# A change to a kernel

A Trainium2 kernel in raw Bass. Each change is traced through the code before it is run; then its result is given, and at the end why.

## The inputs

From the reference program:

~~~python
kernel_name = 'mk_conv_attn_hybrid_d2_conv_nchw512_r4_2ff3ba'
~~~

The reference program's inputs, by name, type and shape:

~~~text
x: float32 [16, 128, 32, 32]
L0_conv_width: float32 []
L0_conv_damp: float32 []
L1_attn_W_q: float32 [128, 128]
L1_attn_W_k: float32 [128, 128]
L1_attn_W_v: float32 [128, 128]
L1_attn_W_out: float32 [128, 128]
L1_ffn_gfc1_w: float32 [128, 128]
L1_ffn_gfc1_b: float32 [128]
L1_ffn_gfc2_w: float32 [8, 128]
L1_ffn_gfc2_b: float32 [8]
L1_ffn_W1: float32 [512, 128]
L1_ffn_b1: float32 [512]
L1_ffn_W2: float32 [128, 512]
L1_ffn_b2: float32 [128]
L1_ffn_ln_g: float32 [128]
L1_ffn_ln_b: float32 [128]
L1_ffn_tv_W1: float32 [8, 512, 128]
L1_ffn_tv_b1: float32 [8, 512]
L1_ffn_tv_W2: float32 [8, 128, 512]
L1_ffn_tv_b2: float32 [8, 128]
L1_ffn_tv_ln_g: float32 [8, 128]
L1_ffn_tv_ln_b: float32 [8, 128]
~~~

## The kernel

This version passes the check below. Parts that the changes do not touch are left out, as marked.

~~~python
from contextlib import ExitStack
import numpy as np
import concourse.bass as bass
from concourse import mybir
F32 = mybir.dt.float32
F16 = mybir.dt.float16
BF16 = mybir.dt.bfloat16
ALU = mybir.AluOpType
ACT = mybir.ActivationFunctionType
AX = mybir.AxisListType
B, C, T = 16, 128, 1024
P = 128
TILES = T // P
NT = B * TILES
HALF = 4
NHALF = NT // HALF
NH, DH = 8, 16
VW = DH + 1
NP = NH // 2
F, E = 512, 8
FC = F // P
# ... lines 22 to 26 left out
NG = B // GB
FI = P // E
FO = F // FI
DO = C // FI
BW = F * C // P
# ... lines 32 to 48 stand in the diff
                    ("hidden_2", 0), ("hidden_hi_2", 0), ("finish", 3)]
FFN_VECTOR_ORDER = [("copy_z", 0), ("stats", 2), ("hidden_lo_0", 1), ("hidden_lo_2", 1), ("add_up", 3),
                    ("mean_var", 2), ("add_eps", 2), ("hidden_hi_1", 0), ("copy_w2", 0), ("shift", 2),
                    ("hidden_hi_3", 0), ("hidden_lo_1", 0), ("hidden_lo_3", 0)]
FFN_GPSIMD_ORDER = [("rsqrt", 2), ("gain", 2)]
def before(stage, other):
    names = [name for name, _ in TENSOR_ORDER]
    skew = dict(TENSOR_ORDER)
    return skew[other] - skew[stage] + (0 if names.index(other) < names.index(stage) else 1)
_COLS = [("cas", P), ("ident", P), ("maskneg", P), ("blk", 2 * VW), ("delta", FI), ("delta2", FI),
         ("onehot", B), ("pos", 1), ("fmask", 1), ("nodc", 1), ("lncoef", P), ("mhalf", HALF)]
# ... lines 60 to 92 left out
def build(nc, d):
    top = ExitStack()
    with top:
        def sb(ctx, name, shape, dt=F32):
            return ctx.enter_context(nc.sbuf_tensor(name, shape, dt))
        def sem(name):
            return top.enter_context(nc.semaphore(name))
        kc = sb(top, "consts", [P, NCONST])
        identb = sb(top, "ident_bf16", [P, P], BF16)
        identh = sb(top, "ident_f16", [P, P], F16)
# ... lines 103 to 130 left out
        s_const = sem("const_loaded")
        s_scal = sem("scalars_loaded")
        s_wts = sem("square_weights_loaded")
        s_small = sem("small_weights_loaded")
        NSMALL = 16 * (1 + 8 + 2 + E)
        s_inv = sem("inverse_ready")
        s_wtr = sem("weights_turned")
        s_wtc = sem("turned_weights_copied")
        x_loaded = [sem(f"x_loaded_{i}") for i in range(2)]
        ones_set = sem("ones_set")
        t1_stored = [sem(f"t1_stored_{i}") for i in range(TILES // 2)]
        ln_done, g2_ready = sem("merged_ln_done"), sem("gate2_ready")
        s_base = sem("base_weights_loaded")
        s_bhi = sem("base_hi_ready")
        s_blo = sem("base_lo_ready")
        base_stored = sem("base_parts_stored")
        base_placed = sem("base_rows_placed")
        s_dch = sem("setup_vector_chain")
        s_ach = sem("setup_scalar_chain")
        s_pch = sem("setup_tensor_chain")
        s_gch = sem("setup_gpsimd_chain")
        early = ExitStack()
        with ExitStack() as su:
            xf = sb(early, "x_f32", [P, 2, HALF * P])
            pk = sb(early, "qk_parts", [P, 4, 2, NH, 4 * DH], F16)
            vp = sb(early, "v_parts", [P, 8, NH, 2 * DH + 1], F16)
            sone = sb(early, "state_ones", [P, NP, 2 * VW])
            yt = sb(early, "t1", [P, TILES, C])
# ... lines 159 to 162 left out
            bwh = sb(early, "base_ffn_hi", [P, 2, BW], F16)
            bwl = sb(early, "base_ffn_lo", [P, 2, BW], F16)
# ... lines 165 to 172 left out
            pa = su.enter_context(nc.psum_tensor("setup_psum", [P, 8, 512], F32))
            SQ = ["L1_attn_W_q", "L1_attn_W_k", "L1_attn_W_v", "L1_attn_W_out", "L1_ffn_gfc1_w"]
            with nc.Block() as block:
                @block.sync
                def _(sp):
                    sp.dma_start(kc[:, :], d["consts"]).then_inc(s_const, 16)
                    sp.dma_start(wid[:, :], d["L0_conv_width"].partition_broadcast(P)).then_inc(s_scal, 16)
                    sp.dma_start(dmp[:, :], d["L0_conv_damp"].partition_broadcast(P)).then_inc(s_scal, 16)
                    for i, name in enumerate(SQ):
                        sp.dma_start(wsq[:, i, :], d[name]).then_inc(s_wts, 16)
# ... lines 183 to 185 left out
                    for i, name in enumerate(("W1", "W2")):
                        flat = d["L1_ffn_" + name].rearrange("a b -> (a b)").rearrange("(p w) -> p w", p=P)
                        sp.dma_start(bw[:, i, :], flat).then_inc(s_base, 16)
# ... lines 189 to 241 left out
                def _(pool):
# ... lines 243 to 245 left out
                    for pair in range(TILES // 2):
                        nc.gpsimd.memset(yt[:, 2 * pair, 0:1], 0.0).then_inc(t1_stored[pair], 16)
                    nc.gpsimd.memset(sone[:, :, :], 1.0)
                    nc.gpsimd.memset(pk[:, :, :, :, :], 0.0)
                    nc.gpsimd.memset(vp[:, :, :, DH:DH + 1], VS).then_inc(ones_set, 1)
                @block.scalar
                def _(act):
# ... lines 253 to 255 left out
                    nc.scalar.activation(bwh[:, :, :], bw[:, :, :], ACT.Copy, scale=WS).then_inc(s_bhi, 1)
                @block.tensor
                def _(pe):
# ... lines 259 to 262 left out
                    for i in range(5):
                        last = nc.tensor.transpose(pa[:, 2 + i // 4, (i % 4) * 128:(i % 4) * 128 + 128], wsq[:, i, :],
                                                   ident)
                    last.then_inc(s_wtr, 1)
# ... lines 267 to 273 left out
        with early, ExitStack() as pa_:
            xh = sb(pa_, "x_hi", [P, 2, HALF * P], F16)
            xl = sb(pa_, "x_lo", [P, 2, HALF * P], F16)
            eq = sb(pa_, "exp_qk", [P, 4, 2 * C])
            rq = sb(pa_, "relu_qk", [P, 4, 2 * C])
            qk = sb(pa_, "qk_f32", [P, 4, 2 * C])
            qkT = sb(pa_, "qkT_parts", [P, 4, 2, NP, P], F16)
            ah = sb(pa_, "scores_hi", [P, 2, NH * P], F16)
            al = sb(pa_, "scores_lo", [P, 2, NH * P], F16)
            sm = sb(pa_, "state_f32", [P, 2, NP, 2 * VW])
            sp2 = sb(pa_, "state_parts", [P, 4, 2, NP, 2 * VW], F16)
            o_ = sb(pa_, "attn_out", [P, 2, C])
            oT = sb(pa_, "attn_outT", [P, 2, C])
            z_ = sb(pa_, "z", [P, 2, C])
            st = sb(pa_, "stats1", [P, 4, 16])
            st2 = sb(pa_, "stats2", [P, 4, 16])
            dn = sb(pa_, "denominators", [P, 2, 2, NH])
            gjunk = sb(pa_, "gate_hidden", [P, P])
# ... lines 292 to 298 stand in the diff
            p_m2 = pa_.enter_context(nc.psum_tensor("p_m2", [P, 512], F32))
# ... lines 300 to 315 stand in the diff
                    eng.wait_ge(s, value)
            def batch(stages, b, old=True, new=True):
                for slot in range(TILES):
                    for k, stage_ in stages:
                        t = slot - k
                        if t >= 0 and new:
                            stage_(b, t)
                        elif t < 0 and old:
                            stage_(b - 1, t + TILES)
            def run(eng, order, stages):
                stages = [(skew, stages[name]) for name, skew in order]
                batch(stages, 0, old=False)
                with eng.Fori(1, B) as b:
                    batch(stages, b)
                batch(stages, B, new=False)
            def cap(n):
                return min(n, NT) if isinstance(n, int) else n
# ... lines 333 to 361 stand in the diff
                        sp.dma_start(dst[0:E, :], d["L1_ffn_" + tvn]).then_inc(s_small, 16)
                        sp.dma_start(dst[E:E + 1, :], d["L1_ffn_" + base].unsqueeze(0)).then_inc(s_small, 16)
                    sp.dma_start(gf1b[:, :], d["L1_ffn_gfc1_b"].unsqueeze(1)).then_inc(s_small, 16)
                    sp.dma_start(gf2b[:, :], d["L1_ffn_gfc2_b"].unsqueeze(1)).then_inc(s_small, 16)
# ... lines 366 to 387 stand in the diff
                def _(pe):
                    mm = nc.tensor.matmul
                    banks = [{"conv": (bn1,), "out_project": (t1_ready,), "gate": (gate_ready,)},
                             {"turn_out": (oT_ready,), "turn_z": (zhi_ready, zlo_ready)}]
                    def bank_read(stage, n):
                        uses = [u for u in banks if stage in u][0]
                        order = [name for name, _ in TENSOR_ORDER if name in uses]
                        previous = order[order.index(stage) - 1]
                        assert TILES - dict(TENSOR_ORDER)[stage] - before(stage, previous) + 1 > 0
                        if isinstance(n, int):
# ... lines 398 to 403 left out
                    def conv(b, t):
                        n = TILES * b + t
                        hf, j = t // HALF, t % HALF
                        if j % 2 == 0:
                            pe.wait_ge(xh_ready, TILES // 2 * b + t // 2 + 1)
                            pe.wait_ge(xl_ready, TILES // 2 * b + t // 2 + 1)
# ... lines 410 to 414 left out
                    def project(b, t):
                        n = TILES * b + t
                        hf, j = t // HALF, t % HALF
                        if j % 2 == 0:
                            pe.wait_ge(xh_ready, TILES // 2 * b + t // 2 + 1)
                            pe.wait_ge(xl_ready, TILES // 2 * b + t // 2 + 1)
                        at_least(pe, exp_ready, n)
                        at_least(pe, relu_ready, n)
                        at_least(pe, vlo_ready, n)
# ... lines 424 to 426 left out
                        mm(p_in[:, :], xl[:, hf, cols], wh[:, C:4 * C], start=False, stop=True).then_inc(in_done, 1)
                    def state(b, t):
                        if t == TILES - 1:
# ... lines 430 to 436 stand in the diff
                            pe.wait_ge(ones_set, 1)
                        at_least(pe, sm_ready, (TILES - 1) * b + t)
                        for a in range(NP):
                            kk = pk[:, t % 4, 1, 2 * a:2 * a + 2, :].rearrange("p h c -> p (h c)")
                            mm(sbank[:, a, :], kk, vp[:, t, 2 * a:2 * a + 2, 0:VW],
                               start=(t == 0 and a == 0), stop=False, skip_group_check=True)
                            last = mm(sbank[:, a, :].rearrange("p (h w) -> p h w", w=VW)[:, :, 0:DH], kk,
# ... lines 444 to 464 stand in the diff
                            mm(bank, identb[:, :], maskb[:, :].unsqueeze(1).broadcast_to([P, NP, P]),
                               start=True, stop=False, skip_group_check=True)
                            for a in range(NP):
                                last = mm(bank[:, a * P:(a + 1) * P],
                                          qkT[r:r + 64, t % 4, 1, a, :], qkT[r:r + 64, t % 4, 0, a, :],
                                          start=False, stop=True, skip_group_check=True)
                            last.then_inc(sc_done[eo], 1)
                        return stage_
                    def values(b, t):
# ... lines 474 to 478 left out
                        if t:
                            pe.wait_ge(sp_ready, (TILES - 1) * b + t)
                        for h in range(NH):
# ... lines 482 to 487 left out
                            last = mm(num[:, h, :], lo, vp[:, t, h, 0:VW], start=False, stop=True,
                                      skip_group_check=True)
                        if t:
                            for a in range(NP):
                                for part in range(2):
                                    last = mm(p_o[:, 2 * VW * a:2 * VW * (a + 1)], qkT[:, t % 4, 0, a, :],
                                              sp2[:, (t - 1) % 4, part, a, :], start=False, stop=True,
                                              skip_group_check=True)
                        last.then_inc(av_done, 1)
                    def turn_out(b, t):
# ... lines 498 to 511 left out
                    def turn_z(b, t):
                        n = TILES * b + t
                        pe.wait_ge(z_ready, n + 1)
                        bank_read("turn_z", n)
                        nc.tensor.transpose(p_m2[:, P:2 * P], z_[:, t % 2, :], ident).then_inc(zt_done, 1)
                    def gate(b, t):
                        n = TILES * b + t
                        pe.wait_ge(zhi_ready, n + 1)
                        pe.wait_ge(zlo_ready, n + 1)
                        bank_read("gate", n)
                        g = p_m1[:, P:2 * P]
                        hi, lo = zh[:, bass.ds(n * P, P)], zl[:, bass.ds(n * P, P)]
                        mm(g, gfh[:, :], hi, start=True, stop=False)
# ... lines 525 to 531 stand in the diff
                    pe.wait_ge(exp_ready, NT)
                    pe.wait_ge(relu_ready, NT)
                    pe.wait_ge(vlo_ready, NT)
                    pe.wait_ge(s_small, NSMALL)
# ... lines 536 to 540 left out
                def _(act):
                    def split_x(b, t):
# ... lines 543 to 550 left out
                        nc.scalar.activation(xh[:, hf, cols], xf[:, hf, cols], ACT.Copy).then_inc(xh_ready, 1)
                    def tv_hi(b, t):
                        if t:
                            return
                        act.wait_ge(ones_set, 1)
# ... lines 556 to 558 left out
                    def read_t1(b, t):
# ... lines 560 to 564 left out
                        nc.scalar.activation(yt[:, t, :], p_m1[:, 0:P], ACT.Copy, scale=1.0 / WSI).then_inc(t1_ready, 1)
                    def v_hi(b, t):
# ... lines 567 to 570 left out
                        nc.scalar.activation(vp[:, t, :, 0:DH],
                                             p_in[:, 2 * C:3 * C].rearrange("p (h i) -> p h i", i=DH),
                                             ACT.Copy, scale=st[:, t % 4, 8:9]).then_inc(vhi_ready, 1)
                    def exp_qk(b, t):
# ... lines 575 to 580 left out
                    def relu_qk(b, t):
# ... lines 582 to 584 left out
                        at_least(act, qk_ready, n - 3)
                        nc.scalar.activation(rq[:, t % 4, :], p_in[:, 0:2 * C], ACT.Relu, scale=st[:, t % 4, 8:9])\
                            .then_inc(relu_ready, 1)
                    def copy_out(b, t):
                        n = TILES * b + t
# ... lines 590 to 602 stand in the diff
                            at_least(act, av_done, n - 1)
                            act.wait_ge(sc_done[eo], n + 1)
                            cols = slice(eo * 512, (eo + 1) * 512)
                            nc.scalar.activation(ah[:, t % 2, cols], p_a[:, cols], ACT.Relu).then_inc(ahi_ready[eo], 1)
                        return stage_
                    def z_hi(b, t):
                        n = TILES * b + t
                        act.wait_ge(ones_set, 1)
                        act.wait_ge(zt_done, n + 1)
                        nc.scalar.activation(zh[:, bass.ds(n * P, P)], p_m2[:, P:2 * P], ACT.Copy).then_inc(zhi_ready, 1)
                    def gate_relu(b, t):
                        n = TILES * b + t
                        if isinstance(n, int) and n == 0:
                            act.wait_ge(s_small, NSMALL)
                        act.wait_ge(ones_set, 1)
                        act.wait_ge(gt_done, n + 1)
# ... lines 619 to 625 stand in the diff
                def _(dve):
                    def stats1(b, t):
                        n = TILES * b + t
                        dve.wait_ge(conv_done, n + 1)
                        nc.vector.bn_stats(st[:, t % 4, 0:6], p_m1[:, 2 * P:3 * P]).then_inc(bn1, 1)
                    def mean_var1(b, t):
                        n = TILES * b + t
                        dve.wait_ge(ones_set, 1)
                        dve.wait_ge(bn1, n + 1)
                        nc.vector.bn_aggr(st[:, t % 4, 6:8], st[:, t % 4, 0:6]).then_inc(mv1, 1)
                    def tv_lo(b, t):
# ... lines 637 to 640 left out
                        nc.vector.scalar_tensor_tensor(tv[1][:, :, cols], tvs[:, :, :], WS, tv[0][:, :, cols],
                                                       ALU.mult, ALU.subtract).then_inc(tv_split, 1)
# ... lines 643 to 647 left out
                    def eps2(b, t):
                        n = TILES * b + t
                        dve.wait_ge(mv2, n + 1)
                        nc.vector.tensor_scalar(st2[:, t % 4, 9:10], st2[:, t % 4, 7:8], EPS, None, ALU.add)\
                            .then_inc(ve2, 1)
                    def v_lo(b, t):
# ... lines 654 to 657 left out
                        nc.vector.scalar_tensor_tensor(
                            vp[:, t, :, VW:VW + DH], p_in[:, 2 * C:3 * C].rearrange("p (h i) -> p h i", i=DH),
                            st[:, t % 4, 8:9], vp[:, t, :, 0:DH], ALU.mult, ALU.subtract).then_inc(vlo_ready, 1)
                    def make_qk(b, t):
                        n = TILES * b + t
                        dve.wait_ge(exp_ready, n + 1)
                        dve.wait_ge(relu_ready, n + 1)
# ... lines 665 to 680 stand in the diff
                        m = (TILES - 1) * b + t
                        dve.wait_ge(su_done, m + 1)
                        at_least(dve, sp_ready, m if t == 0 else m - 1)
                        nc.vector.tensor_tensor(sm[:, t % 2, :, :], sbank,
                                                kcol("blk").unsqueeze(1).broadcast_to([P, NP, 2 * VW]), ALU.mult)\
                            .then_inc(sm_ready, 1)
                    def scores_lo(eo):
                        def stage_(b, t):
                            n = TILES * b + t
                            at_least(dve, av_done, n - 1)
                            dve.wait_ge(ahi_ready[eo], n + 1)
                            cols = slice(eo * 512, (eo + 1) * 512)
                            nc.vector.scalar_tensor_tensor(al[:, t % 2, cols], p_a[:, cols], 0.0, ah[:, t % 2, cols],
                                                           ALU.max, ALU.subtract).then_inc(alo_ready[eo], 1)
                        return stage_
                    def denominator(b, t):
                        n = TILES * b + t
                        dve.wait_ge(av_done, n + 1)
# ... lines 699 to 711 left out
                    def stats2(b, t):
                        n = TILES * b + t
                        dve.wait_ge(t1_ready, n + 1)
                        nc.vector.bn_stats(st2[:, t % 4, 0:6], yt[:, t, :]).then_inc(bn2, 1)
                    def mean_var2(b, t):
                        n = TILES * b + t
                        dve.wait_ge(ones_set, 1)
                        dve.wait_ge(bn2, n + 1)
                        nc.vector.bn_aggr(st2[:, t % 4, 6:8], st2[:, t % 4, 0:6]).then_inc(mv2, 1)
                    def z_lo(b, t):
                        n = TILES * b + t
                        dve.wait_ge(zhi_ready, n + 1)
                        cols = bass.ds(n * P, P)
                        nc.vector.tensor_tensor(zl[:, cols], p_m2[:, P:2 * P], zh[:, cols], ALU.subtract)\
                            .then_inc(zlo_ready, 1)
                    dve.wait_ge(s_bhi, 1)
# ... lines 728 to 734 stand in the diff
                        "z_lo": z_lo})
                    dve.wait_ge(ln_done, 1)
                    nc.vector.tensor_copy(gf2T[:, :], p_in[:, 0:E]).then_inc(g2_ready, 1)
                    nc.vector.tensor_copy(lng[:, :], p_in[:, C:2 * C])
                    nc.vector.tensor_copy(lnb[:, :], p_in[:, 2 * C:2 * C + 1])
                    dve.wait_ge(g2_ready, 1)
                    nc.vector.tensor_copy(gf2rep[:, :, :], gf2T[:, :].unsqueeze(2).broadcast_to([P, E, FI]))
                @block.gpsimd
                def _(pool):
                    mhalf = kc[:, COL["mhalf"][0]:COL["mhalf"][0] + 1]
                    def rsqrt1(b, t):
                        n = TILES * b + t
                        s = st[:, t % 4, :]
                        pool.wait_ge(ve1, n + 1)
                        nc.gpsimd.tensor_tensor(s[:, 8:9], s[:, 9:10], mhalf, ALU.pow).then_inc(rstd1, 1)
                    def rsqrt2(b, t):
                        n = TILES * b + t
# ... lines 752 to 760 stand in the diff
                            last = nc.gpsimd.tensor_tensor(lo, src, pk[:, t % 4, w, :, 0:DH], ALU.subtract)
                        last.then_inc(lo_ready, 1)
                    def state_hi(b, t):
                        if t == TILES - 1:
                            return
                        m = (TILES - 1) * b + t
                        pool.wait_ge(sm_ready, m + 1)
                        at_least(pool, av_done, TILES * b + t - 2)
                        nc.gpsimd.tensor_tensor(sp2[:, t % 4, 0, :, :], sm[:, t % 2, :, :], sone[:, :, :], ALU.mult)\
                            .then_inc(sh_ready, 1)
                    def state_lo(b, t):
                        if t == TILES - 1:
                            return
                        pool.wait_ge(sh_ready, (TILES - 1) * b + t + 1)
                        nc.gpsimd.tensor_tensor(sp2[:, t % 4, 1, :, :], sm[:, t % 2, :, :], sp2[:, t % 4, 0, :, :],
                                                ALU.subtract).then_inc(sp_ready, 1)
                    def split_x(b, t):
                        if t % 2:
                            return
                        hf, j = t // HALF, t % HALF
                        cols = slice(j * P, (j + 2) * P)
# ... lines 782 to 805 stand in the diff
            gsum = sb(pb, "gate_hidden_batch_sums", [P, B])
            gbf = sb(pb, "gate_blocks_f32", [P, B, FI])
            gbh = sb(pb, "gate_blocks_hi", [P, B, FI], F16)
            gbl = sb(pb, "gate_blocks_lo", [P, B, FI], F16)
            b1m = sb(pb, "merged_b1", [P, FC, B])
            b1s = sb(pb, "merged_b1_of_batch", [P, 2, FC])
            b2s = sb(pb, "merged_b2_rows", [64, C], F16)
            b2f = sb(pb, "merged_b2_f32", [B, C])
            wm1 = [sb(pb, f"merged_W1_{s}", [P, GB * F], F16) for s in ("hi", "lo")]
            wm2 = [sb(pb, f"merged_W2_{s}", [P, FC, GB * C], F16) for s in ("hi", "lo")]
# ... lines 816 to 827 left out
            ps = pb.enter_context(nc.psum_tensor("psb", [P, 8, 512], F32))
            (b1_ready, gs_ready, g_done, g9r, b12_done, b_chain, gb_ready, mg_done, mhi_ready, mlo_ready,
             z_copied, w2_copied, f2_done, fbn, fmv, fve, frs, fsh, n_ready, gain_ready, v_ready,
             t_done, ob_ready) = [sem(s) for s in (
# ... lines 832 to 834 left out
            up_done, h_ready, hhi_ready, hlo_ready = [[sem(f"{s}_{c}") for c in range(FC)] for s in
                                                      ("up_done", "h_ready", "hhi_ready", "hlo_ready")]
            b2_cleared = sem("b2_rows_cleared")
            t1_loaded = [sem(f"t1_loaded_{i}") for i in range(2)]
            out_stored = [sem(f"out_stored_{i}") for i in range(2)]
            NB_ = 16
            NQ = 2 * GB
            def at_least(eng, s, value):
                if not isinstance(value, int) or value > 0:
                    eng.wait_ge(s, value)
            HB = 4
            MERGE_PARTS = [range(0, 7), range(7, 12), range(12, NB_)]
            def run(eng, g, order, stages, merge_next=None):
                stages = [(skew, stages[name]) for name, skew in order]
                for slot in range(HB):
                    for k, stage_ in stages:
                        if slot >= k:
                            stage_(g, 0, slot - k)
                with eng.Fori(1, NQ // HB) as pair:
                    for slot in range(HB):
                        for k, stage_ in stages:
                            stage_(g, pair + (slot - k) // HB, (slot - k) % HB)
                for slot in range(NQ, NQ + HB - 1):
                    for k, stage_ in stages:
                        if slot - k < NQ:
                            stage_(g, (slot - k) // HB, (slot - k) % HB)
                    if merge_next and g + 1 < NG:
                        merge_next(g + 1, MERGE_PARTS[slot - NQ])
            def merged_views(kind, i, part):
                src = ps[:, i % 4, :].rearrange("p (j m) -> p m j", j=4)
                if kind == 0:
                    dst = wm1[part][:, :].rearrange("p (m o) -> p m o", o=FO)[:, :, 4 * i:4 * i + 4]
                else:
                    dst = wm2[part][:, i // 2, :].rearrange("p (m o) -> p m o", o=DO)
                    dst = dst[:, :, 4 * (i % 2):4 * (i % 2) + 4]
                return src, dst
            with nc.Block() as block:
                @block.sync
                def _(sp):
                    def load(g, bl, hf):
                        q = NQ * g + 2 * bl + hf
                        if not (isinstance(bl, int) and bl == 0):
                            sp.wait_ge(v_ready, q - 1)
                        sp.dma_start(t1b[:, hf, :, :].rearrange("p a c -> p (a c)"), d["t1"][bass.ds(q * P, P), :])\
                            .then_inc(t1_loaded[hf], 16)
                    def store(g, bl, hf):
                        b = GB * g + bl
                        sp.wait_ge(ob_ready, 2 * b + hf + 1)
                        sp.dma_start(d["out"][bass.ds(b * P, P), hf * 512:(hf + 1) * 512], ob[:, hf, :])\
                            .then_inc(out_stored[hf], 16)
                    for g in range(NG):
                        if g:
                            sp.wait_ge(v_ready, NQ * g)
# ... lines 888 to 895 left out
                    sp.wait_ge(out_stored[0], 16 * (B + 1))
                    sp.wait_ge(out_stored[1], 16 * (B + 1))
                @block.tensor
                def _(pe):
# ... lines 900 to 902 left out
                    mm(ps[0:E, 5, 0:B], gf2T[:, :], gsum[:, :], start=True, stop=True).then_inc(g_done, 1)
                    def merge_biases():
# ... lines 905 to 908 left out
                        mm(ps[0:B, 7, 0:C], g9[:, :], t9b2[:, :], start=True, stop=True).then_inc(b12_done, 1)
                    def merge(g, banks_):
                        for k in banks_:
# ... lines 912 to 917 left out
                            for j in range(4):
# ... lines 919 to 930 left out
                                last = mm(o, base[:, c0:c0 + P], delta2h[:, :, :].rearrange("p b i -> p (b i)"),
                                          start=False, stop=True)
                            last.then_inc(mg_done, 1)
# ... lines 934 to 944 left out
                    def down(j):
                        def stage_(g, pair, h):
# ... lines 947 to 956 left out
                            for c in range(FC):
# ... lines 958 to 962 left out
                                last = mm(o, lo, w2b[:, bb, 0, c, :], start=False, stop=(c == FC - 1))
                            if j == HALF - 1:
                                last.then_inc(f2_done, 1)
                        return stage_
                    def turn(g, pair, h):
                        q, hf = NQ * g + HB * pair + h, h % 2
                        pe.wait_ge(v_ready, q + 1)
                        at_least(pe, ob_ready, q)
                        for j in range(HALF):
                            last = nc.tensor.transpose(ps[:, 6 + hf, j * P:(j + 1) * P], rn[:, hf, j, :], ident)
                        last.then_inc(t_done, 1)
# ... lines 974 to 984 left out
                def _(act):
                    def merged_hi(g, banks_):
                        for k in banks_:
# ... lines 988 to 993 left out
                            src, dst = merged_views(kind, i, 0)
                            nc.scalar.activation(dst, src, ACT.Copy).then_inc(mhi_ready, 1)
# ... lines 996 to 1015 left out
                    def normalise(g, pair, h):
                        q, hf = NQ * g + HB * pair + h, h % 2
                        act.wait_ge(fsh, q + 1)
                        at_least(act, t_done, q - 1)
                        for j in range(HALF):
                            last = nc.scalar.activation(rn[:, hf, j, :], ps[:, 4 + hf, j * P:(j + 1) * P], ACT.Identity,
                                                        bias=rr[:, hf, 1, j:j + 1], scale=rr[:, hf, 0, j:j + 1])
                        last.then_inc(n_ready, 1)
# ... lines 1024 to 1036 left out
                def _(dve):
# ... lines 1038 to 1052 left out
                    nc.vector.tensor_tensor(gbl[:, :, :], gbf[:, :, :], gbh[:, :, :], ALU.subtract).then_inc(gb_ready, 1)
# ... lines 1054 to 1060 left out
                    def merged_lo(g, banks_):
                        for k in banks_:
                            kind, i = k // 8, k % 8
                            dve.wait_ge(mhi_ready, NB_ * g + k + 1)
                            src, hi = merged_views(kind, i, 0)
                            _, lo = merged_views(kind, i, 1)
                            nc.vector.tensor_tensor(lo, src, hi, ALU.subtract).then_inc(mlo_ready, 1)
                    def copy_z(g, pair, h):
# ... lines 1069 to 1074 left out
                        for part, src in enumerate((zh, zl)):
                            last = nc.vector.tensor_copy(zs[:, hf, part, :], src[:, bass.ds(q * HALF * P, HALF * P)])
                        last.then_inc(z_copied, 1)
                    def copy_w2(g, pair, h):
# ... lines 1079 to 1084 left out
                        for part in range(2):
                            last = nc.vector.tensor_copy(w2b[:, bb, part, :, :], wm2[part][:, :, bass.ds(bl * C, C)])
# ... lines 1087 to 1102 left out
                    def stats(g, pair, h):
                        q, hf = NQ * g + HB * pair + h, h % 2
                        dve.wait_ge(f2_done, q + 1)
                        for j in range(HALF):
                            last = nc.vector.bn_stats(rs[:, hf, j, :], ps[:, 4 + hf, j * P:(j + 1) * P])
                        last.then_inc(fbn, 1)
                    def mean_var(g, pair, h):
# ... lines 1110 to 1112 left out
                        for j in range(HALF):
                            last = nc.vector.bn_aggr(rmv[:, hf, j, :], rs[:, hf, j, :])
# ... lines 1115 to 1162 left out
def kernel(**inputs):
# ... lines 1164 to 1175 left out
    for name, a in arrays.items():
        aps[name[3:]] = nc.dram_tensor(name, a.shape, mybir.dt.from_np(a.dtype), kind="ExternalInput").ap()
    aps["t1"] = nc.dram_tensor("t1_rows", (NHALF * P, HALF * C), F32, kind="Internal").ap()
    aps["base_parts"] = nc.dram_tensor("base_parts", (2, 2, P, BW), F16, kind="Internal").ap()
    aps["out"] = nc.dram_tensor("out_0", (B * C, T), F32, kind="ExternalOutput").ap()
# ... lines 1181 to 1183 left out
~~~

## The check

Each version is built for the chip and then run in the instruction-level simulator with its race detector on. The run must end, and the outputs must be finite and agree with the reference within bounds. A version can fail by a data race, a semaphore race, a deadlock, NaN or inf, wrong values, a read of memory that it has not written, or a refusal by the build. The simulator fills memory that was never written with NaN and refuses most reads of bytes that still belong to an earlier tile. The race detector takes semaphore waits and drains, with what follows from them, as order. Queue order serves between TensorE's matmuls and transposes, except in the row-tile case below; on another engine it does not order a compute instruction's write after an earlier compute instruction's read, whatever the distance. It also counts as data races, when nothing orders them, two engines on one PSUM bank and 32-partition quadrant, reads included; two matmuls from different row tiles of one tiling mode into one bank and quadrant; and two Pool instructions in which different Q7 cores both read or both write the same 16 partitions, the cores being counted from each operand's start partition. A wait on an engine's compute instruction covers its earlier compute instructions. Most reads of SBUF or PSUM bytes last written under another tensor's name are refused, padding included.

## Change 1, to the kernel above

~~~diff
--- before.py
+++ after.py
@@ -32,17 +32,18 @@
 TVW = FO * C // B
 EPS = 1e-5
 BIG = -1.0e30
-TENSOR_ORDER = [("scores_0", 3), ("scores_1", 3), ("turn", 2), ("turn_out", 5), ("conv", 0), ("values", 4),
+TENSOR_ORDER = [("scores_0", 3), ("scores_1", 3), ("turn_out", 5), ("conv", 0), ("values", 4),
                 ("gate", 8), ("turn_z", 7), ("project", 0), ("state", 1), ("out_project", 5)]
 SCALAR_ORDER = [("split_x", 0), ("z_hi", 8), ("exp_qk", 1), ("relu_qk", 1), ("read_t1", 6), ("tv_hi", 0),
-                ("v_hi", 1), ("scores_hi_0", 3), ("scores_hi_1", 3), ("copy_out", 5), ("copy_qk", 2),
+                ("v_hi", 1), ("scores_hi_0", 3), ("scores_hi_1", 3), ("copy_out", 5), ("q_hi", 1),
                 ("gate_relu", 8)]
 VECTOR_ORDER = [("denominator", 5), ("read_state", 2), ("invert", 5), ("z_lo", 8), ("divide", 5),
-                ("make_qk", 1), ("stats2", 6), ("qk_hi", 1), ("stats1", 0), ("mean_var2", 6), ("tv_lo", 0),
+                ("make_qk", 1), ("normalise", 7), ("stats2", 6), ("stats1", 0), ("mean_var2", 6), ("tv_lo", 0),
                 ("v_lo", 1), ("mean_var1", 0), ("eps1", 0), ("eps2", 6), ("scores_lo_0", 3),
                 ("scores_lo_1", 3)]
-GPSIMD_ORDER = [("rsqrt2", 7), ("split_x", 0), ("state_hi", 2), ("normalise", 7), ("state_lo", 2),
-                ("qk_lo", 1), ("rsqrt1", 0), ("centre", 6)]
+GPSIMD_ORDER = [("rsqrt2", 7), ("split_x", 0), ("state_hi", 2), ("state_lo", 2),
+                ("k_hi", 1), ("qk_lo", 1), ("rsqrt1", 0)]
+SYNC_ORDER = [("load_x", 0), ("load_tv", 0), ("store", 7), ("turn", 2)]
 FFN_TENSOR_ORDER = [("up_0", 0), ("up_3", 0), ("up_1", 0), ("down_0", 1), ("down_1", 1), ("down_2", 1),
                     ("down_3", 1), ("up_2", 0), ("turn", 3)]
 FFN_SCALAR_ORDER = [("hidden_3", 0), ("hidden_1", 0), ("hidden_hi_0", 0), ("hidden_0", 0), ("normalise", 2),
@@ -292,7 +293,6 @@
             tvs = sb(pa_, "tv_share", [P, 2, TVW])
             p_in = pa_.enter_context(nc.psum_tensor("p_in", [P, 3 * C], F32))
             p_m1 = pa_.enter_context(nc.psum_tensor("p_m1", [P, 512], F32))
-            p_tr = pa_.enter_context(nc.psum_tensor("p_tr", [P, 2, NP, P], F16))
             p_a = pa_.enter_context(nc.psum_tensor("p_a", [P, NH * P], F32))
             p_o = pa_.enter_context(nc.psum_tensor("p_o", [P, 512], F32))
             p_s = pa_.enter_context(nc.psum_tensor("p_s", [P, 512], F32))
@@ -300,16 +300,17 @@
             num = p_o[:, 0:NH * VW].rearrange("p (h w) -> p h w", w=VW)
             sbank = p_s[:, 0:NP * 2 * VW].rearrange("p (a w) -> p a w", w=2 * VW)
             (xh_ready, xl_ready, conv_done, in_done, bn1, mv1, ve1, rstd1, vhi_ready, exp_ready, relu_ready, vlo_ready,
-             qk_ready, hi_ready, lo_ready, tr_done, qkT_ready, su_done, sm_ready, sh_ready, sp_ready,
+             qk_ready, qhi_ready, khi_ready, lo_ready, su_done, sm_ready, sh_ready, sp_ready,
              av_done, den1, den2, o_ready, ot_done, oT_ready, wo_done,
-             t1_ready, bn2, mv2, ve2, rstd2, zc_ready, z_ready, zt_done, zhi_ready, zlo_ready, gt_done, gate_ready) = [
+             t1_ready, bn2, mv2, ve2, rstd2, z_ready, zt_done, zhi_ready, zlo_ready, gt_done, gate_ready) = [
                 sem(s) for s in (
                     "xh_ready xl_ready conv_done in_done bn1 mv1 ve1 rstd1 vhi_ready exp_ready relu_ready vlo_ready "
-                    "qk_ready hi_ready lo_ready tr_done qkT_ready su_done sm_ready sh_ready sp_ready "
+                    "qk_ready qhi_ready khi_ready lo_ready su_done sm_ready sh_ready sp_ready "
                     "av_done den1 den2 o_ready ot_done oT_ready wo_done "
-                    "t1_ready bn2 mv2 ve2 rstd2 zc_ready z_ready zt_done zhi_ready zlo_ready gt_done gate_ready").split()]
+                    "t1_ready bn2 mv2 ve2 rstd2 z_ready zt_done zhi_ready zlo_ready gt_done gate_ready").split()]
             sc_done, ahi_ready, alo_ready = [[sem(f"{name}_{eo}") for eo in range(2)] for name in
                                              ("sc_done", "ahi_ready", "alo_ready")]
+            qk_turned = [sem(f"qk_turned_{i}") for i in range(4)]
             tv_loaded, tv_hi_ready, tv_split = sem("tv_loaded"), sem("tv_hi_ready"), sem("tv_split")
             def at_least(eng, s, value):
                 if not isinstance(value, int) or value > 0:
@@ -333,29 +334,45 @@
             with nc.Block() as block:
                 @block.sync
                 def _(sp):
-                    def load(b, hf):
-                        q = 2 * b + hf
-                        at_least(sp, xh_ready, 2 * (q - 1))
-                        at_least(sp, xl_ready, 2 * (q - 1))
-                        sp.dma_start(xf[:, hf, :], d["x"][bass.ds(b * P, P), hf * HALF * P:(hf + 1) * HALF * P])\
+                    def load_x(b, t):
+                        if t % HALF:
+                            return
+                        hf = t // HALF
+                        sp.wait_ge(ones_set, 1)
+                        sp.wait_ge(xh_ready, TILES // 2 * b + 2 * (hf + 1))
+                        sp.wait_ge(xl_ready, TILES // 2 * b + 2 * (hf + 1))
+                        sp.dma_start(xf[:, hf, :], d["x"][bass.ds((b + 1) * P, P), hf * HALF * P:(hf + 1) * HALF * P])\
                             .then_inc(x_loaded[hf], 16)
-                    def load_tv(b):
-                        if not isinstance(b, int):
-                            sp.wait_ge(tv_split, b)
+                    def turn(b, t):
+                        n = TILES * b + t
+                        sp.wait_ge(ones_set, 1)
+                        sp.wait_ge(lo_ready, n + 1)
+                        sp.wait_ge(qhi_ready, n + 1)
+                        sp.wait_ge(khi_ready, n + 1)
+                        at_least(sp, av_done, n - 3)
+                        sp.dma_start_transpose(qkT[:, t % 4, :, :, :].rearrange("p w a c -> p (w a) c"),
+                                               pk[:, t % 4, :, :, :].rearrange("p w h c -> p (w h c)"))\
+                            .then_inc(qk_turned[t % 4], 16)
+                    def load_tv(b, t):
+                        if t != 1:
+                            return
+                        sp.wait_ge(ones_set, 1)
+                        sp.wait_ge(tv_split, b + 1)
+                        tv_rows(b + 1)
+                    def tv_rows(b):
                         for i, src in enumerate((d["L1_ffn_tv_W1"].rearrange("e (i o) d -> (e i) (o d)", i=FI),
                                                  d["L1_ffn_tv_W2"].rearrange("e (i o) f -> (e i) (o f)", i=FI))):
                             sp.dma_start(tvs[:, i, :], src[:, bass.ds(b * TVW, TVW)]).then_inc(tv_loaded, 16)
-                    def store(b, pair):
+                    def store(b, t):
+                        if t % 2 == 0:
+                            return
+                        pair = t // 2
                         hf, i = pair // 2, pair % 2
                         sp.wait_ge(t1_ready, TILES * b + 2 * (pair + 1))
                         sp.dma_start(d["t1"][bass.ds((2 * b + hf) * P, P), 2 * C * i:2 * C * (i + 1)],
                                      yt[:, 2 * pair:2 * pair + 2, :].rearrange("p a c -> p (a c)"))\
                             .then_inc(t1_stored[pair], 16)
-                    load_tv(0)
-                    for part, (done, src) in enumerate(((s_bhi, bwh), (s_blo, bwl))):
-                        sp.wait_ge(done, 1)
-                        sp.dma_start(d["base_parts"][part].rearrange("i p w -> p i w"), src[:, :, :])\
-                            .then_inc(base_stored, 16)
+                    tv_rows(0)
                     sp.dma_start(g2n[:, :], d["L1_ffn_gfc2_w"]).then_inc(s_small, 16)
                     for dst, tvn, base in ((l9g, "tv_ln_g", "ln_g"), (l9b, "tv_ln_b", "ln_b"),
                                            (t9b1, "tv_b1", "b1"), (t9b2, "tv_b2", "b2")):
@@ -366,22 +383,25 @@
                     for e in range(E):
                         sp.dma_start(gf2brep[e * FI:(e + 1) * FI, :],
                                      d["L1_ffn_gfc2_b"][e:e + 1].partition_broadcast(FI)).then_inc(s_small, 16)
+                    stages = [(skew, {"load_x": load_x, "load_tv": load_tv, "store": store, "turn": turn}[name])
+                              for name, skew in SYNC_ORDER]
+                    no_loads = [(skew, {"store": store, "turn": turn}[name])
+                                for name, skew in SYNC_ORDER if not name.startswith("load")]
+                    batch(stages, 0, old=False)
+                    for part, (done, src) in enumerate(((s_bhi, bwh), (s_blo, bwl))):
+                        sp.wait_ge(done, 1)
+                        sp.dma_start(d["base_parts"][part].rearrange("i p w -> p i w"), src[:, :, :])\
+                            .then_inc(base_stored, 16)
                     sp.wait_ge(base_stored, 32)
                     for i, rows in enumerate((w1s, w2s)):
                         for part in range(2):
                             sp.dma_start(rows[part * FI:(part + 1) * FI, :],
                                          d["base_parts"][part, i].rearrange("(a r) w -> a (r w)", a=FI))\
                                 .then_inc(base_placed, 16)
-                    with sp.Fori(1, B) as b:
-                        load(b, 0)
-                        load_tv(b)
-                        store(b - 1, 0)
-                        store(b - 1, 1)
-                        load(b, 1)
-                        store(b - 1, 2)
-                        store(b - 1, 3)
-                    for pair in range(TILES // 2):
-                        store(B - 1, pair)
+                    with sp.Fori(1, B - 1) as b:
+                        batch(stages, b)
+                    batch(no_loads, B - 1)
+                    batch(no_loads, B, new=False)
                     for pair in range(TILES // 2):
                         sp.wait_ge(t1_stored[pair], 16 * (B + 1))
                 @block.tensor
@@ -430,7 +450,7 @@
                             return
                         n = TILES * b + t
                         pe.wait_ge(lo_ready, n + 1)
-                        pe.wait_ge(hi_ready, n + 1)
+                        pe.wait_ge(khi_ready, n + 1)
                         pe.wait_ge(vlo_ready, n + 1)
                         pe.wait_ge(vhi_ready, n + 1)
                         if n == 0 if isinstance(n, int) else False:
@@ -444,21 +464,10 @@
                                       vp[:, t, 2 * a:2 * a + 2, VW:VW + DH],
                                       start=False, stop=True, skip_group_check=True)
                         last.then_inc(su_done, 1)
-                    def turn(b, t):
-                        n = TILES * b + t
-                        pe.wait_ge(lo_ready, n + 1)
-                        pe.wait_ge(hi_ready, n + 1)
-                        at_least(pe, qkT_ready, n)
-                        for w in range(2):
-                            for a in range(NP):
-                                last = nc.tensor.transpose(
-                                    p_tr[:, w, a, :], pk[:, t % 4, w, 2 * a:2 * a + 2, :].rearrange("p h c -> p (h c)"),
-                                    identh[:, :])
-                        last.then_inc(tr_done, 1)
                     def scores(eo):
                         def stage_(b, t):
                             n = TILES * b + t
-                            pe.wait_ge(qkT_ready, n + 1)
+                            pe.wait_ge(qk_turned[t % 4], 32 * b + 16 * (t // 4 + 1))
                             at_least(pe, ahi_ready[eo], n)
                             at_least(pe, alo_ready[eo], n)
                             bank, r = p_a[:, eo * 512:(eo + 1) * 512], 64 * eo
@@ -525,7 +534,7 @@
                         mm(g, gfl[:, :], hi, start=False, stop=False)
                         mm(g, gfh[:, :], lo, start=False, stop=True).then_inc(gt_done, 1)
                     pe.wait_ge(ones_set, 1)
-                    run(pe, TENSOR_ORDER, {"conv": conv, "project": project, "state": state, "turn": turn,
+                    run(pe, TENSOR_ORDER, {"conv": conv, "project": project, "state": state,
                         "scores_0": scores(0), "scores_1": scores(1),
                         "values": values, "turn_out": turn_out, "out_project": out_project, "turn_z": turn_z,
                         "gate": gate})
@@ -590,13 +599,15 @@
                         act.wait_ge(ot_done, n + 1)
                         at_least(act, wo_done, n - 1)
                         nc.scalar.activation(oT[:, t % 2, :], p_m2[:, 0:P], ACT.Copy).then_inc(oT_ready, 1)
-                    def copy_qk(b, t):
-                        n = TILES * b + t
-                        act.wait_ge(tr_done, n + 1)
-                        at_least(act, av_done, n - 3)
-                        nc.scalar.activation(qkT[:, t % 4, :, :, :].rearrange("p w a c -> p (w a c)"),
-                                             p_tr[:, :, :, :].rearrange("p w a c -> p (w a c)"), ACT.Copy)\
-                            .then_inc(qkT_ready, 1)
+                    def q_hi(b, t):
+                        n = TILES * b + t
+                        act.wait_ge(ones_set, 1)
+                        act.wait_ge(qk_ready, n + 1)
+                        at_least(act, sc_done[1], n - 3)
+                        src = qk[:, t % 4, 0:C].rearrange("p (h i) -> p h i", i=DH)
+                        dst = pk[:, t % 4, 0, :, :].rearrange("p h (a b i) -> p h a b i", a=2, b=2)[:, :, :, 0, :]
+                        nc.scalar.activation(dst, src.unsqueeze(2).broadcast_to([P, NH, 2, DH]), ACT.Copy)\
+                            .then_inc(qhi_ready, 1)
                     def scores_hi(eo):
                         def stage_(b, t):
                             n = TILES * b + t
@@ -619,7 +630,7 @@
                         nc.scalar.activation(gjunk[:, :], p_m1[:, P:2 * P], ACT.Relu, bias=gf1b[:, 0:1], scale=1.0 / WS,
                                              accum_out=ghs[:, bass.ds(n, 1)]).then_inc(gate_ready, 1)
                     run(act, SCALAR_ORDER, {"tv_hi": tv_hi, "split_x": split_x, "read_t1": read_t1, "v_hi": v_hi,
-                        "exp_qk": exp_qk, "relu_qk": relu_qk, "copy_qk": copy_qk,
+                        "exp_qk": exp_qk, "relu_qk": relu_qk, "q_hi": q_hi,
                         "scores_hi_0": scores_hi(0), "scores_hi_1": scores_hi(1),
                         "copy_out": copy_out, "z_hi": z_hi, "gate_relu": gate_relu})
                 @block.vector
@@ -665,16 +676,13 @@
                         at_least(dve, lo_ready, n - 3)
                         nc.vector.scalar_tensor_tensor(qk[:, t % 4, :], eq[:, t % 4, :], 1.0, rq[:, t % 4, :],
                                                        ALU.min, ALU.add).then_inc(qk_ready, 1)
-                    def qk_hi(b, t):
-                        n = TILES * b + t
-                        dve.wait_ge(qk_ready, n + 1)
-                        at_least(dve, tr_done, n - 3)
-                        for w in range(2):
-                            src = qk[:, t % 4, w * C:(w + 1) * C].rearrange("p (h i) -> p h i", i=DH)
-                            dst = pk[:, t % 4, w, :, :].rearrange("p h (a b i) -> p h a b i", a=2, b=2)
-                            dst = dst[:, :, :, 0, :] if w == 0 else dst[:, :, 0, :, :]
-                            last = nc.vector.tensor_copy(dst, src.unsqueeze(2).broadcast_to([P, NH, 2, DH]))
-                        last.then_inc(hi_ready, 1)
+                    def normalise(b, t):
+                        n = TILES * b + t
+                        dve.wait_ge(mv2, n + 1)
+                        dve.wait_ge(rstd2, n + 1)
+                        at_least(dve, zt_done, n - 1)
+                        nc.vector.tensor_scalar(z_[:, t % 2, :], yt[:, t, :], st2[:, t % 4, 6:7], st2[:, t % 4, 8:9],
+                                                ALU.subtract, ALU.mult).then_inc(z_ready, 1)
                     def read_state(b, t):
                         if t == TILES - 1:
                             return
@@ -728,7 +736,7 @@
                     nc.vector.scalar_tensor_tensor(bwl[:, :, :], bw[:, :, :], WS, bwh[:, :, :], ALU.mult, ALU.subtract)\
                         .then_inc(s_blo, 1)
                     run(dve, VECTOR_ORDER, {"tv_lo": tv_lo, "stats1": stats1, "mean_var1": mean_var1, "v_lo": v_lo,
-                        "make_qk": make_qk, "qk_hi": qk_hi, "read_state": read_state,
+                        "make_qk": make_qk, "normalise": normalise, "read_state": read_state,
                         "scores_lo_0": scores_lo(0), "scores_lo_1": scores_lo(1), "denominator": denominator,
                         "invert": invert, "divide": divide,
                         "stats2": stats2, "mean_var2": mean_var2, "eps1": eps1, "eps2": eps2,
@@ -752,9 +760,18 @@
                         s = st2[:, t % 4, :]
                         pool.wait_ge(ve2, n + 1)
                         nc.gpsimd.tensor_tensor(s[:, 8:9], s[:, 9:10], mhalf, ALU.pow).then_inc(rstd2, 1)
+                    def k_hi(b, t):
+                        n = TILES * b + t
+                        pool.wait_ge(ones_set, 1)
+                        pool.wait_ge(qk_ready, n + 1)
+                        at_least(pool, sc_done[1], n - 3)
+                        src = qk[:, t % 4, C:2 * C].rearrange("p (h i) -> p h i", i=DH)
+                        dst = pk[:, t % 4, 1, :, 0:2 * DH].rearrange("p h (b i) -> p h b i", b=2)
+                        nc.gpsimd.tensor_copy(dst, src.unsqueeze(2).broadcast_to([P, NH, 2, DH])).then_inc(khi_ready, 1)
                     def qk_lo(b, t):
                         n = TILES * b + t
-                        pool.wait_ge(hi_ready, n + 1)
+                        pool.wait_ge(qhi_ready, n + 1)
+                        pool.wait_ge(khi_ready, n + 1)
                         for w in range(2):
                             src = qk[:, t % 4, w * C:(w + 1) * C].rearrange("p (h i) -> p h i", i=DH)
                             lo = pk[:, t % 4, w, :, (1 + w) * DH:(2 + w) * DH]
@@ -782,24 +799,9 @@
                         pool.wait_ge(xh_ready, TILES // 2 * b + t // 2 + 1)
                         nc.gpsimd.tensor_tensor(xl[:, hf, cols], xf[:, hf, cols], xh[:, hf, cols], ALU.subtract)\
                             .then_inc(xl_ready, 1)
-                    def centre(b, t):
-                        n = TILES * b + t
-                        pool.wait_ge(mv2, n + 1)
-                        at_least(pool, zt_done, n)
-                        nc.gpsimd.tensor_tensor(z_[:, t % 2, :], yt[:, t, :],
-                                                st2[:, t % 4, 6:7].broadcast_to([P, C]), ALU.subtract)\
-                            .then_inc(zc_ready, 1)
-                    def normalise(b, t):
-                        n = TILES * b + t
-                        pool.wait_ge(zc_ready, n + 1)
-                        pool.wait_ge(rstd2, n + 1)
-                        nc.gpsimd.tensor_tensor(z_[:, t % 2, :], z_[:, t % 2, :],
-                                                st2[:, t % 4, 8:9].broadcast_to([P, C]), ALU.mult)\
-                            .then_inc(z_ready, 1)
                     run(pool, GPSIMD_ORDER, {"rsqrt1": rsqrt1, "qk_lo": qk_lo,
                         "state_hi": state_hi, "state_lo": state_lo, "split_x": split_x,
-                        "rsqrt2": rsqrt2,
-                        "centre": centre, "normalise": normalise})
+                        "rsqrt2": rsqrt2, "k_hi": k_hi})
         with ExitStack() as pb:
             grep = sb(pb, "gate_by_row", [P, B])
             g9 = sb(pb, "gate_and_one", [E + 1, B])
~~~

### Trace

1. Hunks in order.
   - Orders: PE `turn`, ACT `copy_qk`, DVE `qk_hi` and Pool `centre` and `normalise` leave. ACT `q_hi` (1), Pool `k_hi` (1) and DVE `normalise` (7) enter, with `SYNC_ORDER` = load_x 0, load_tv 0, store 7, turn 2.
   - Memory: PSUM tensor `p_tr` goes.
   - Semaphores: `hi_ready`, `tr_done`, `qkT_ready` and `zc_ready` go. `qhi_ready`, `khi_ready` and `qk_turned[0..3]` come.
   - Sync: loads, stores and a DMA transpose pk -> qkT run in slot order. The base-part stores move behind batch 0.
   - PE: `state` waits `khi_ready`; `scores` waits `qk_turned[t % 4]`.
   - ACT: `q_hi` writes pk w=0 hi.
   - DVE: `normalise` writes z_.
   - Pool: `k_hi` writes pk w=1 hi, `qk_lo` waits both hi semaphores, and the two z stages go.

2. Transpose shape and legality. The source is pk[:, t%4] as [P, 1024] fp16; the destination is qkT as [P, 8, 128] fp16 in SBUF. The Trainium skill's DMA page asks for HWDGE, a 2-byte dtype, a partition count that is a multiple of 16, and an SBUF destination. SP issues it, with 128 partitions. Only one stream (SP) transposes, so the two-stream corruption does not arise. The blocks are 8 × 128 columns in (w a) order, the order in which the removed PE transposes filled p_tr.

3. pk contents. For w=0, hi goes to a=0,b=0 (0:16) and a=1,b=0 (32:48), lo to 16:32, and 48:64 stays zero. For w=1, hi goes to 0:32 and lo to 32:48. These match the removed `qk_hi`. The zeros come from Pool's memset, and both new writers wait `ones_set`. Operands are SBUF, so Pool is a legal engine.

4. Can `qk_turned` be met by the wrong DMA? Index 2 serves t=2 and t=6. The targets are 32b+16 and 32b+32, so for b=1 they are 48 and 64. turn(n) waits `av_done` ≥ n-3, so values(n-4) is done. It follows scores(n-4) on PE, which waited for turn(n-4)'s 16. Only one DMA per semaphore is in flight, so this closes.

5. Does a new pk write overtake a read? `q_hi` and `k_hi` wait `sc_done[1]` ≥ n-3, so scores_1(n-4) is done. That followed turn(n-4), which waited `lo_ready`, and so `qk_lo`'s reads. state(n-4) precedes scores_1(n-4) on PE by two slots. qk itself is held by `make_qk`'s wait on `lo_ready` n-3, behind both hi reads. No unordered pair is left here.

6. DVE `normalise`. z_ slot t%2 is held by `zt_done` ≥ n-1, which means turn_z(n-2) is done. st2 6:7 is rewritten by mean_var2(n+4), which waits bn2 of stats2(n+4), a DVE instruction in slot n+10 after normalise(n) in slot n+7. rsqrt2(n+4) waits ve2 from the same later DVE stretch. yt[t] is rewritten by ACT read_t1(n+8) in slot n+14. Before that, ACT z_hi(n) waited `zt_done` n+1, which follows `z_ready`. Ordered.

7. Sync's order against the slots. `batch` walks the slots and, inside each, the listed stages. With b=0, old=False:
   - slot 0: load_x(0,0), waits `xh_ready` ≥ 2 and `xl_ready` ≥ 2.
   - slot 1: load_tv(0,1), waits `tv_split` ≥ 1.
   - slot 2: turn(0,0).
   - slot 3: turn(0,1).
   - slot 4: load_x(0,4), waits `xh_ready` ≥ 4 and `xl_ready` ≥ 4, and only then turn(0,2).

   Question for slot 0: can both reach 2 with no turn issued? Pool `split_x` works on even t with one increment each, so the second comes in slot 2. Before it, Pool slot 1 has `k_hi(0)` and `qk_lo(0)`, and ACT slot 1 has exp, relu, v_hi and `q_hi(0)`. scores begins in slot 3. No turn is needed, and this load goes through.

8. Slot 4: can `xl_ready` reach 4 with turn(0,2) not issued? Its fourth increment is Pool split_x(0,6) in Pool slot 6 (t=0,2,4,6 give 1,2,3,4). Pool slot 5 comes first and holds qk_lo(4): `pool.wait_ge(qhi_ready, n + 1)` with n=4, so `qhi_ready` ≥ 5. That increment is ACT `q_hi(4)`, in ACT slot 5. SCALAR_ORDER puts ("scores_hi_0", 3) before ("q_hi", 1), so ACT slot 5 first runs scores_hi_0(2), with `act.wait_ge(sc_done[eo], n + 1)`: `sc_done[0]` ≥ 3. The third increment comes from PE scores_0(2), which waits `qk_turned[2]` ≥ 16. Only turn(0,2) supplies that, and it stands behind load_x(0,4) on Sync.

9. Is there another way round? Nothing else increments `qk_turned[2]`, and in t < 2 the turns feed indices 0 and 1. The load needs both semaphores at 4; step 8 blocks `xl_ready` using printed lines alone. `xh_ready` = 4 also needs ACT split_x(0,6) if ACT follows Pool's numbering, but its leading lines are left out and are not needed. Setup's x loads touch `x_loaded` only. An engine executes its queue's waits in order, so Sync cannot pass load_x to reach the turn. The ring is Sync load_x(0,4) -> Pool split_x(0,6) -> Pool qk_lo(4) -> ACT q_hi(4) -> ACT scores_hi_0(2) -> PE scores_0(2) -> Sync turn(0,2) -> Sync load_x(0,4). Timing does not enter.

10. The removed version's `load(b, hf)` waited the same kind of counts, but Sync then carried no turn that `scores` needed, so this ring did not exist.

11. Remaining places. The base stores wait s_bhi and s_blo, set before the run loops, but now lie behind the stuck batch. store(b,t) has skew 7 and waits `t1_ready` 8b+2(pair+1); store(0,1) would be in slot 8, behind the same block. `no_loads` covers B-1, and the `Fori(1, B - 1)` loads reach batch 15 at most, so no load goes out of bounds.

12. Weighing: the data orders and semaphore counts close. The ring of step 9 is met in batch 0, slot 4, on every schedule, before any output exists. The forecast is a deadlock.

Verdict before the run: it deadlocks (chance of passing: 3 in 100).

### Result

The version deadlocked.

~~~text
DeadlockException: Deadlock detected!
simulate(): machine quiescent with 7 timeline(s) still parked — deadlock:
  Core 0: SP waits for ACT, ACT waits for PE, PE waits for SP.
  The program has branches, so an instruction said to be still to come may never run.
  Core 0: SP is stuck at I-221 (EventSemaphore, just before kernel.py:344): xh_ready (Sem125) is 3 and must be >= 4. ACT I-2327 (Activation, kernel.py:560) would add 1, but comes 6 instructions after I-2317, where ACT is stuck; 4 more instructions would add to it.
  Core 0: ACT is stuck at I-2317 (Activation, kernel.py:617): sc_done_0 (Sem163) is 2 and must be >= 3. PE I-667 (Matmult, kernel.py:477) would add 1, but comes 5 instructions after I-662, where PE is stuck; 13 more instructions would add to it.
  Core 0: PE is stuck at I-662 (EventSemaphore, just before kernel.py:474): qk_turned_2 (Sem171) is 0 and must be >= 16. SP I-227 (DmaTransposeAnt, kernel.py:353) would add 16, but comes 4 instructions after I-221, where SP is stuck; 5 more instructions would add to it.
  Core 0: DVE is stuck at I-3034 (BNStats, kernel.py:641): conv_done (Sem127) is 5 and must be >= 6. PE I-681 (Matmult, kernel.py:434) would add 1, but comes 15 instructions after I-662, where PE is stuck; 10 more instructions would add to it.
  Core 0: PL is stuck at I-3848 (EventSemaphore, just before kernel.py:778): qhi_ready (Sem138) is 4 and must be >= 5. ACT I-2326 (Activation, kernel.py:609) would add 1, but comes 5 instructions after I-2317, where ACT is stuck; 11 more instructions would add to it.
~~~

## Trying a fix

Steps 8 and 9 found it: `xh_ready` 3 of 4 on SP, `sc_done_0` 2 of 3 on ACT, `qk_turned_2` 0 of 16 on PE. Later batches' `load_x(b, 0)` would likewise block `turn(8b-2)`. Both need a later Sync slot; skew 3 supplies it.

~~~diff
--- before.py
+++ after.py
@@ -44,5 +44,5 @@
 GPSIMD_ORDER = [("rsqrt2", 7), ("split_x", 0), ("state_hi", 2), ("state_lo", 2),
                 ("k_hi", 1), ("qk_lo", 1), ("rsqrt1", 0)]
-SYNC_ORDER = [("load_x", 0), ("load_tv", 0), ("store", 7), ("turn", 2)]
+SYNC_ORDER = [("load_x", 3), ("load_tv", 0), ("store", 7), ("turn", 2)]
 FFN_TENSOR_ORDER = [("up_0", 0), ("up_3", 0), ("up_1", 0), ("down_0", 1), ("down_1", 1), ("down_2", 1),
                     ("down_3", 1), ("up_2", 0), ("turn", 3)]
~~~

The loads move to slots 3 and 7 and wait for splits of slots 2 and 6, whose scores need turns issued two slots before the load. Skew 3 keeps both loads inside their batch, so `no_loads` still drops none and counts stay. Their data is needed five slots later. The store and tv waits also look backward. The remaining risk is a wait in a left-out line, or a race or transpose fault that the deadlock hid. Chance of passing: 85 in 100.

The patched version passed the check.

The patched version passed, so the ring is gone and the data and semaphore orders hold in the check; it was not run on a chip. The patch cures the fault and keeps every wait. The forecast's "two slots before the load" is off: load_x(0,4) in slot 7 needs turn(0,2) of slot 4, three slots earlier. "Both need a later Sync slot" is too strong as well: by the printed lines, `load_x` listed after `turn` at skew 0 would also put turn(0,2) ahead of load_x(0,4), and turn(8b-2) ahead of load_x(b,0) (not run).

## Why change 1 failed

The rule comes from the code and the message: instructions behind an unmet wait on the same engine are not issued. Before the change the transposes sat on PE, so no Sync load stood ahead of a turn that `scores` needed. The Trainium skill's page on debugging hangs lists unsatisfiable semaphore waits as a cause, so a chip would hang too (not run).

The trace in hindsight. Steps 7 to 9 decided it. The message's shorter ring runs through `xh_ready`, which step 9 named as also needing split_x(0,6).

Step 9 is false in "Nothing else increments `qk_turned[2]`": turn(0,6) has 6 % 4 = 2, and the message counts 5 more adding instructions. All stand behind the load, so the ring holds.

Step 7 left `tv_split` ≥ 1 to partly left-out lines; Sync reaching slot 4 settles it. Steps 5 and 6, on data order, could not be settled by the deadlocked run; the patched version keeps those lines and passed with the race detector on.

To carry over. When DMAs that compute depends on join an in-order queue with prefetches, lay both out slot by slot. Check that no prefetch's wait needs progress that a DMA later in that same queue must enable.
